# Pipeline pacing: wider skew between the adapter and FFN stages, later up/down loads, and a single reordered loop for the GPSIMD gathers and scatters

A Trainium2 kernel in raw Bass, reviewed for correctness before it was run.

## The reference

~~~python
import numpy as np
import jax
import jax.numpy as jnp
def _softmax(x, axis=-1):
    return jax.nn.softmax(x, axis=axis)
def _gelu(x):
    return jax.nn.gelu(x, approximate=True)
def _silu(x):
    return jax.nn.silu(x)
def _sigmoid(x):
    return jax.nn.sigmoid(x)
def _layernorm(x, axis=-1, eps=1e-05):
    m = jnp.mean(x, axis=axis, keepdims=True)
    v = jnp.var(x, axis=axis, keepdims=True)
    return (x - m) / jnp.sqrt(v + eps)
def _scatter_add(tgt, idx, src, axis=0):
    return tgt.at[idx].add(src)
def _segment_sum(src, seg, n):
    return jax.ops.segment_sum(src, seg, n)
kernel_name = 'mk_adaln_ffn_d1_seqx_r4_86e2f0'
def setup_inputs(seed: int=0):
    np.random.seed(seed)
    _w = jnp.asarray
    def _rec_inputs():
        import jax
        import jax.numpy as jnp
        _rk = jax.random.key(seed)
        x = -7.109e-05 + 0.9999 * jax.random.normal(jax.random.fold_in(_rk, 1), (8, 256, 1024), jnp.float32)
        _lenS = 256 - jax.random.randint(jax.random.fold_in(_rk, 7), (8,), 0, max(1, 256 // 4) + 1, jnp.int32)
        _lenS2 = 256 - jax.random.randint(jax.random.fold_in(_rk, 8), (8,), 0, max(1, 256 // 4) + 1, jnp.int32)
        itok_B_0_15 = jax.random.randint(jax.random.fold_in(_rk, 11), (8,), 0, 16, jnp.int32)
        return (x, itok_B_0_15)
    x, itok_B_0_15 = _rec_inputs()
    def _L0_cond_setup():
        import jax, jax.numpy as jnp
        import numpy as np
        MAX_LORAS = 16
        IN, OUT = (1024, 1024)
        B, S = (8, 512)
        key = jax.random.key(seed)
        k1, k2, k3 = jax.random.split(key, 3)
        x = jax.random.normal(k1, (B, S, IN), dtype=jnp.float32)
        adapter_ids = jax.random.randint(k2, (B,), 0, MAX_LORAS)
        weight = jax.random.normal(k3, (MAX_LORAS, OUT, IN), dtype=jnp.float32) * 0.02
        return {'x': x, 'adapter_ids': adapter_ids, 'weight': weight}
    _L0_cond_all = _L0_cond_setup()
    _L0_cond_in = {k: v for k, v in _L0_cond_all.items() if k in ('weight',)}
    del _L0_cond_all
    def _L0_ffn_setup():
        import jax, jax.numpy as jnp
        import numpy as np
        B, L, H, Dh, M = (4, 512, 16, 64, 256)
        D = H * Dh
        key = jax.random.key(seed)
        kx, ku, kd, kp = jax.random.split(key, 4)
        x = jax.random.normal(kx, (B, L, D), dtype=jnp.float32)
        up = jax.random.normal(ku, (H, Dh, M), dtype=jnp.float32)
        down = jax.random.normal(kd, (H, M, Dh), dtype=jnp.float32)
        perm = jax.random.permutation(kp, D)
        return {'x': x, 'up': up, 'down': down, 'perm': perm}
    _L0_ffn_all = _L0_ffn_setup()
    _L0_ffn_in = {k: v for k, v in _L0_ffn_all.items() if k in ('up', 'down', 'perm')}
    del _L0_ffn_all
    return {'x': x, 'itok_B_0_15': itok_B_0_15, 'L0_cond_weight': _L0_cond_in['weight'], 'L0_ffn_up': _L0_ffn_in['up'], 'L0_ffn_down': _L0_ffn_in['down'], 'L0_ffn_perm': _L0_ffn_in['perm']}
def reference(x, itok_B_0_15, L0_cond_weight, L0_ffn_up, L0_ffn_down, L0_ffn_perm):
    import jax
    import jax.numpy as jnp
    def _L0_cond_ref(x, adapter_ids, weight):
        import jax, jax.numpy as jnp
        import numpy as np
        MAX_LORAS = 16
        IN, OUT = (1024, 1024)
        B, S = (8, 512)
        w = weight[adapter_ids]
        return jnp.einsum('bsi,boi->bso', x, w)
    def _L0_ffn_ref(x, up, down, perm):
        import jax, jax.numpy as jnp
        import numpy as np
        B, L, H, Dh, M = (4, 512, 16, 64, 256)
        D = H * Dh
        b, l, Dm = x.shape
        h, d = (up.shape[0], up.shape[1])
        unperm = jnp.argsort(perm)
        t = x.reshape(b * l, Dm)
        t = t[:, perm]
        t = t.reshape(b * l, h, d)
        t = jnp.einsum('bhd,hdm->bhm', t, up)
        t = jax.nn.gelu(t, approximate=False)
        t = jnp.einsum('bhm,hmd->bhd', t, down)
        t = t.reshape(b * l, h * d)
        t = t[:, unperm]
        out = t.reshape(b, l, Dm)
        return out
    x = x + _L0_ffn_ref(_L0_cond_ref(x, itok_B_0_15, L0_cond_weight), L0_ffn_up, L0_ffn_down, L0_ffn_perm)
    return x
_drawn_inputs = setup_inputs
def setup_inputs(seed=0):
    import zlib
    import numpy as np
    out = dict(_drawn_inputs(seed))
    spreads = {}
    factors = {}
    for name, (base, spread) in spreads.items():
        noise = np.random.default_rng([zlib.crc32(name.encode()), seed]).standard_normal(out[name].shape)
        drawn = base * np.exp(spread * noise) if base else spread * noise
        out[name] = jnp.asarray(drawn.astype(out[name].dtype))
    for name, factor in factors.items():
        out[name] = (out[name] * factor).astype(out[name].dtype)
    return out
~~~

## The kernel before

This version passed the check below.

~~~python
from contextlib import ExitStack
import numpy as np
import concourse.bass as bass
from concourse import mybir
F32 = mybir.dt.float32
F32R = mybir.dt.float32r
I32 = mybir.dt.int32
ALU = mybir.AluOpType
ACT = mybir.ActivationFunctionType
P = 128
B, S, D = 8, 256, 1024
NW = 16
H, DH, M = 16, 64, 256
KT = D // P
OU = 256
OT = OU // P
LPB = D // OU
BC = 2
CH = B // BC
TOK = BC * S
LU = BC * LPB
FU = H // 2
MT = M // P
HALF = KT // 2
NL = B * LPB
NF = CH * FU
FIRST = [(0, 1), (1, 3), (3, 5), (5, KT)]
PIECES = len(FIRST)
X_BY_ACT = 2
WARM = 4
WRAW, WS, XS = 4, 2, 2
YS, TG, SS, HS, XR = 4, 6, 2, 2, 10
SKEW = 11
STEPS = NF + SKEW
UP_STEPS = (7, 8)
UP_HEADS = FU // len(UP_STEPS)
UP_AFTER, DOWN_AFTER = 5, 6
ROWS_AHEAD, LAG = 3, 5
def build(nc, x_cols, x_rows, w, up, down, perm, ids, out_rows):
    y_rows = nc.dram_tensor("y_rows", [CH * D, TOK], F32, kind="Internal").ap()
    ctx = ExitStack()
    with ctx:
        def sb(name, shape, dt):
            return ctx.enter_context(nc.sbuf_tensor(name, shape, dt))
        def pb(name, shape):
            return ctx.enter_context(nc.psum_tensor(name, shape, F32))
        def sem(name):
            return ctx.enter_context(nc.semaphore(name))
        ones = sb("ones", [P, TOK], F32)
        idx = sb("idx", [P, CH, FU], I32)
        w_raw = sb("w_raw", [P, WRAW, KT, OU], F32)
        w_hi = sb("w_hi", [P, WS, KT, OU], F32R)
        w_lo = sb("w_lo", [P, WS, KT, OU], F32R)
        x_raw = sb("x_raw", [P, KT, S], F32)
        x_hi = sb("x_hi", [P, XS, KT, S], F32R)
        x_lo = sb("x_lo", [P, XS, KT, S], F32R)
        up_hi = sb("up_hi", [P, FU, M], F32R)
        up_lo = sb("up_lo", [P, FU, M], F32R)
        down_sb = sb("down_sb", [P, H, MT, DH], F32)
        y_out = sb("y_out", [P, YS, OT, S], F32)
        t_raw = sb("t_raw", [P, TG, TOK], F32)
        t_hi = sb("t_hi", [P, SS, TOK], F32R)
        t_lo = sb("t_lo", [P, SS, TOK], F32R)
        hidden = sb("hidden", [P, HS, MT, 2, TOK], F32)
        rows = sb("rows", [P, XR, TOK], F32)
        up_raw = hidden[:, 0, :, :, :].rearrange("p m h t -> p (m h t)").rearrange("p (f m) -> p f m", f=FU)
        ps_y = [pb(f"ps_y{i}", [P, OT, S]) for i in range(2)]
        ps_up = [pb(f"ps_up{m}", [P, 2, TOK]) for m in range(MT)]
        ps_dn = [pb(f"ps_dn{i}", [P, TOK]) for i in range(2)]
        perm_in = sem("perm_in")
        first_w_in = [sem(f"first_w_in{n}") for n in range(PIECES)]
        first_x_in = [sem(f"first_x_in{n}") for n in range(PIECES)]
        second_w_in = [sem(f"second_w_in{n}") for n in range(2)]
        w_in = [sem(f"w_in{i}") for i in range(WRAW)]
        x_in = sem("x_in")
        up_in = sem("up_in")
        down_in = sem("down_in")
        y_parked = [sem(f"y_parked{i}") for i in range(YS)]
        t_in = [sem(f"t_in{i}") for i in range(TG)]
        rows_in = [sem(f"rows_in{i}") for i in range(XR)]
        out_written = [sem(f"out_written{i}") for i in range(XR)]
        ones_set = sem("ones_set")
        first_w_hi = sem("first_w_hi")
        first_w_lo = sem("first_w_lo")
        first_x_hi = sem("first_x_hi")
        first_x_lo = sem("first_x_lo")
        idx_ready = sem("idx_ready")
        w_hi_done = sem("w_hi_done")
        w_lo_done = sem("w_lo_done")
        x_hi_done = sem("x_hi_done")
        x_lo_done = sem("x_lo_done")
        up_hi_done = sem("up_hi_done")
        up_lo_done = sem("up_lo_done")
        lora_done = sem("lora_done")
        y_copied = sem("y_copied")
        t_hi_done = sem("t_hi_done")
        t_lo_done = sem("t_lo_done")
        up_done = sem("up_done")
        gelu_done = sem("gelu_done")
        down_done = sem("down_done")
        added = sem("added")
        block = ctx.enter_context(nc.Block(no_gpsimd_drain=True))
        def lora_of(n):
            return n if n < NL else None
        def ffn_of(n):
            return n - SKEW if n >= SKEW else None
        def w_landed(g):
            return 16 * (g // WRAW + (g % WRAW > 1))
        @block.sync
        def _(sp):
            def adapter_of(b):
                return sp.value_load(ids[0:1, b:b + 1], min_val=0, max_val=NW - 1)
            def w_rows(adapter, i, k):
                return w[bass.ds(adapter * LPB + i, 1), :, k, :].rearrange("a p k o -> (a p) k o")
            def load_w(g, adapter):
                if g == WRAW:
                    sp.wait_ge(first_w_lo, PIECES)
                elif g > WRAW:
                    sp.wait_ge(w_lo_done, 2 * (g - WRAW))
                sp.dma_start(w_raw[:, g % WRAW, :, :], w_rows(adapter, g % LPB, slice(0, KT))).then_inc(w_in[g % WRAW], 16)
            def load_x(b):
                if b == 1:
                    sp.wait_ge(first_x_lo, PIECES)
                else:
                    sp.wait_ge(x_lo_done, b - 1)
                sp.dma_start(x_raw[:, :, :], x_cols[b, :, :, :]).then_inc(x_in, 16)
            adapter = adapter_of(0)
            for n in range(PIECES):
                k = slice(*FIRST[n])
                sp.dma_start(w_raw[:, 0, k, :], w_rows(adapter, 0, k)).then_inc(first_w_in[n], 16)
                if n + 1 >= X_BY_ACT and n + 1 < PIECES:
                    k = slice(*FIRST[n + 1])
                    sp.dma_start(x_raw[:, k, :], x_cols[0, :, k, :]).then_inc(first_x_in[n + 1], 16)
            for n in range(2):
                k = slice(n * HALF, (n + 1) * HALF)
                sp.dma_start(w_raw[:, 1, k, :], w_rows(adapter, 1, k)).then_inc(second_w_in[n], 16)
            for g in range(2, NL):
                if g % LPB == 0:
                    adapter = adapter_of(g // LPB)
                load_w(g, adapter)
                if g % LPB == 3 and g // LPB + 1 < B:
                    load_x(g // LPB + 1)
                if g == UP_AFTER:
                    sp.dma_start(up_raw[:, :, :], up).then_inc(up_in, 16)
                if g == DOWN_AFTER:
                    sp.dma_start(down_sb[:, :, :, :], down).then_inc(down_in, 16)
        @block.gpsimd
        def _(pool):
            pool.dma_start(idx[:, 0, :], perm).then_inc(perm_in, 16)
            pool.wait_ge(perm_in, 16)
            for chunk in range(1, CH):
                nc.gpsimd.tensor_scalar(idx[:, chunk, :], idx[:, 0, :], D * chunk, None, ALU.add).then_inc(idx_ready, 1)
            pool.wait_ge(idx_ready, CH - 1)
            def rows_of(f):
                return bass.IndirectOffsetOnAxis(ap=idx[:, f // FU, f % FU:f % FU + 1], axis=0)
            def gather_t(f):
                chunk = f // FU
                if f % FU == 0:
                    for s in range(YS):
                        pool.wait_ge(y_parked[s], 16 * (LU // YS) * (chunk + 1))
                if f >= TG:
                    pool.wait_ge(t_lo_done, f - TG + 1)
                nc.gpsimd.indirect_dma_start(t_raw[:, f % TG, :], None, y_rows[0:D * (chunk + 1), :],
                                             rows_of(f)).then_inc(t_in[f % TG], 16)
            def gather_rows(f):
                if f >= XR:
                    pool.wait_ge(out_written[f % XR], 16 * (f // XR))
                nc.gpsimd.indirect_dma_start(rows[:, f % XR, :], None, x_rows, rows_of(f)).then_inc(rows_in[f % XR], 16)
            def scatter(f):
                pool.wait_ge(added, f + 1)
                nc.gpsimd.indirect_dma_start(out_rows, rows_of(f), rows[:, f % XR, :], None).then_inc(out_written[f % XR], 16)
            pool.wait_ge(lora_done, LU - 2)
            for f in range(ROWS_AHEAD):
                gather_rows(f)
            for f in range(NF):
                gather_t(f)
                if f + ROWS_AHEAD < NF:
                    gather_rows(f + ROWS_AHEAD)
                if f >= LAG:
                    scatter(f - LAG)
            for f in range(NF - LAG, NF):
                scatter(f)
            for s in range(XR):
                pool.wait_ge(out_written[s], 16 * ((NF - 1 - s) // XR + 1))
        @block.scalar
        def _(act):
            def w_high(g):
                if g == 1:
                    act.wait_ge(second_w_in[0], 16)
                else:
                    act.wait_ge(w_in[g % WRAW], w_landed(g))
                if g >= WS:
                    act.wait_ge(lora_done, g - WS + 1)
                for n in range(2):
                    k = slice(n * HALF, (n + 1) * HALF)
                    if g == 1 and n == 1:
                        act.wait_ge(second_w_in[1], 16)
                    nc.scalar.activation(w_hi[:, g % WS, k, :], w_raw[:, g % WRAW, k, :], ACT.Copy).then_inc(w_hi_done, 1)
            def x_high(b):
                act.wait_ge(x_in, 16 * b)
                if b >= XS:
                    act.wait_ge(lora_done, LPB * (b - XS + 1))
                nc.scalar.activation(x_hi[:, b % XS, :, :], x_raw[:, :, :], ACT.Copy).then_inc(x_hi_done, 1)
            def up_high(n):
                f = slice(n * UP_HEADS, (n + 1) * UP_HEADS)
                act.wait_ge(up_in, 16)
                nc.scalar.activation(up_hi[:, f, :], up_raw[:, f, :], ACT.Copy).then_inc(up_hi_done, 1)
            def y_copy(g):
                act.wait_ge(lora_done, g + 1)
                if g >= YS:
                    act.wait_ge(y_parked[g % YS], 16 * (g // YS))
                if g == 0:
                    nc.scalar.activation(y_out[:, 0, 0, :], ps_y[0][:, 0, :], ACT.Copy)
                    nc.scalar.activation(y_out[:, 0, 1, :], ps_dn[0][:, 0:S], ACT.Copy).then_inc(y_copied, 1)
                else:
                    nc.scalar.activation(y_out[:, g % YS, :, :], ps_y[g % 2][:, :, :], ACT.Copy).then_inc(y_copied, 1)
            def y_park(g):
                row = (g // LU) * D + (g % LPB) * OU
                tok = (g // LPB % BC) * S
                act.wait_ge(y_copied, g + 1)
                act.dma_start(y_rows[row:row + OU, tok:tok + S].rearrange("(o p) s -> p o s", o=OT),
                              y_out[:, g % YS, :, :]).then_inc(y_parked[g % YS], 16)
            def t_high(f):
                act.wait_ge(t_in[f % TG], 16 * (f // TG + 1))
                if f >= SS:
                    act.wait_ge(up_done, MT * (f - SS + 1))
                nc.scalar.activation(t_hi[:, f % SS, :], t_raw[:, f % TG, :], ACT.Copy).then_inc(t_hi_done, 1)
            def gelu(f):
                if f == 0:
                    act.wait_ge(up_lo_done, len(UP_STEPS))
                if f >= HS:
                    act.wait_ge(down_done, f - HS + 1)
                for m in range(MT):
                    act.wait_ge(up_done, MT * f + m + 1)
                    nc.scalar.activation(hidden[:, f % HS, m, :, :], ps_up[m][:, :, :], ACT.Gelu).then_inc(gelu_done, 1)
            for n in range(X_BY_ACT):
                k = slice(*FIRST[n])
                act.dma_start(x_raw[:, k, :], x_cols[0, :, k, :]).then_inc(first_x_in[n], 16)
            def first_x_high(n):
                k = slice(*FIRST[n])
                act.wait_ge(first_x_in[n], 16)
                nc.scalar.activation(x_hi[:, 0, k, :], x_raw[:, k, :], ACT.Copy).then_inc(first_x_hi, 1)
            def first_w_high(n):
                k = slice(*FIRST[n])
                act.wait_ge(first_w_in[n], 16)
                nc.scalar.activation(w_hi[:, 0, k, :], w_raw[:, 0, k, :], ACT.Copy).then_inc(first_w_hi, 1)
            for n in range(X_BY_ACT):
                first_x_high(n)
            first_w_high(0)
            for n in range(1, PIECES):
                if n >= X_BY_ACT:
                    first_x_high(n)
                first_w_high(n)
            for n in range(STEPS):
                g, f = lora_of(n), ffn_of(n)
                if g is not None:
                    if g + 1 < NL:
                        w_high(g + 1)
                    if g % LPB == 1 and g // LPB + 1 < B:
                        x_high(g // LPB + 1)
                    if g in UP_STEPS:
                        up_high(UP_STEPS.index(g))
                if n + 1 == SKEW:
                    t_high(0)
                elif f is not None and f + 1 < NF:
                    t_high(f + 1)
                if g is not None:
                    y_copy(g)
                    y_park(g)
                if f is not None:
                    gelu(f)
        @block.vector
        def _(dve):
            def w_low(g):
                for n in range(2):
                    k = slice(n * HALF, (n + 1) * HALF)
                    dve.wait_ge(w_hi_done, 2 * (g - 1) + n + 1)
                    nc.vector.tensor_tensor(w_lo[:, g % WS, k, :], w_raw[:, g % WRAW, k, :],
                                            w_hi[:, g % WS, k, :].bitcast(F32), ALU.subtract).then_inc(w_lo_done, 1)
            def x_low(b):
                dve.wait_ge(x_hi_done, b)
                nc.vector.tensor_tensor(x_lo[:, b % XS, :, :], x_raw[:, :, :], x_hi[:, b % XS, :, :].bitcast(F32),
                                        ALU.subtract).then_inc(x_lo_done, 1)
            def up_low(n):
                f = slice(n * UP_HEADS, (n + 1) * UP_HEADS)
                dve.wait_ge(up_hi_done, n + 1)
                nc.vector.tensor_tensor(up_lo[:, f, :], up_raw[:, f, :], up_hi[:, f, :].bitcast(F32),
                                        ALU.subtract).then_inc(up_lo_done, 1)
            def t_low(f):
                dve.wait_ge(t_hi_done, f + 1)
                nc.vector.tensor_tensor(t_lo[:, f % SS, :], t_raw[:, f % TG, :], t_hi[:, f % SS, :].bitcast(F32),
                                        ALU.subtract).then_inc(t_lo_done, 1)
            def add_x(f):
                dve.wait_ge(rows_in[f % XR], 16 * (f // XR + 1))
                dve.wait_ge(down_done, f + 1)
                nc.vector.tensor_tensor(rows[:, f % XR, :], ps_dn[f % 2][:, :], rows[:, f % XR, :], ALU.add).then_inc(added, 1)
            def first_x_low(n):
                k = slice(*FIRST[n])
                dve.wait_ge(first_x_hi, n + 1)
                nc.vector.tensor_tensor(x_lo[:, 0, k, :], x_raw[:, k, :], x_hi[:, 0, k, :].bitcast(F32),
                                        ALU.subtract).then_inc(first_x_lo, 1)
            def first_w_low(n):
                k = slice(*FIRST[n])
                dve.wait_ge(first_w_hi, n + 1)
                nc.vector.tensor_tensor(w_lo[:, 0, k, :], w_raw[:, 0, k, :], w_hi[:, 0, k, :].bitcast(F32),
                                        ALU.subtract).then_inc(first_w_lo, 1)
            nc.vector.memset(ones[:, :], 1.0).then_inc(ones_set, 1)
            for n in range(X_BY_ACT):
                first_x_low(n)
            first_w_low(0)
            for n in range(1, PIECES):
                if n >= X_BY_ACT:
                    first_x_low(n)
                first_w_low(n)
            for n in range(STEPS):
                g, f = lora_of(n), ffn_of(n)
                if f is not None and f > 1:
                    add_x(f - 2)
                if g is not None:
                    if g + 1 < NL:
                        w_low(g + 1)
                    if g % LPB == 1 and g // LPB + 1 < B:
                        x_low(g // LPB + 1)
                    if g in UP_STEPS:
                        up_low(UP_STEPS.index(g))
                if n + 1 == SKEW:
                    t_low(0)
                elif f is not None and f + 1 < NF:
                    t_low(f + 1)
            add_x(NF - 2)
            add_x(NF - 1)
        @block.tensor
        def _(pe):
            def warm():
                pe.wait_ge(ones_set, 1)
                for n in range(WARM):
                    nc.tensor.matmul(ps_up[0][:, 0, :], ones[:, 0:P], ones[:, :], start=True, stop=True)
            def first_lora_unit():
                accs = (ps_y[0][:, 0, :], ps_dn[0][:, 0:S])
                for n in range(PIECES):
                    ks = range(*FIRST[n])
                    pe.wait_ge(first_x_hi, n + 1)
                    pe.wait_ge(first_w_hi, n + 1)
                    for o, acc in enumerate(accs):
                        col = slice(o * P, (o + 1) * P)
                        for k in ks:
                            nc.tensor.matmul(acc, w_hi[:, 0, k, col], x_hi[:, 0, k, :], start=(k == 0), stop=False)
                    pe.wait_ge(first_x_lo, n + 1)
                    pe.wait_ge(first_w_lo, n + 1)
                    for o, acc in enumerate(accs):
                        col = slice(o * P, (o + 1) * P)
                        for k in ks:
                            nc.tensor.matmul(acc, w_hi[:, 0, k, col], x_lo[:, 0, k, :], start=False, stop=False)
                            last = nc.tensor.matmul(acc, w_lo[:, 0, k, col], x_hi[:, 0, k, :], start=False, stop=(k == KT - 1))
                last.then_inc(lora_done, 1)
            def lora_unit(g):
                b, ws = g // LPB, g % WS
                xs = b % XS
                if g % LPB == 0:
                    pe.wait_ge(x_lo_done, b)
                if g >= 2:
                    pe.wait_ge(y_copied, g - 1)
                for o in range(OT):
                    col = slice(o * P, (o + 1) * P)
                    acc = ps_y[g % 2][:, o, :]
                    for k in range(KT):
                        if o == 0 and k % HALF == 0:
                            pe.wait_ge(w_lo_done, 2 * (g - 1) + k // HALF + 1)
                        nc.tensor.matmul(acc, w_hi[:, ws, k, col], x_hi[:, xs, k, :], start=(k == 0), stop=False)
                        nc.tensor.matmul(acc, w_hi[:, ws, k, col], x_lo[:, xs, k, :], start=False, stop=False)
                        last = nc.tensor.matmul(acc, w_lo[:, ws, k, col], x_hi[:, xs, k, :], start=False, stop=(k == KT - 1))
                last.then_inc(lora_done, 1)
            def up_unit(f):
                if f == 0:
                    pe.wait_ge(up_lo_done, len(UP_STEPS))
                pe.wait_ge(t_lo_done, f + 1)
                ts = f % SS
                for m in range(MT):
                    col = slice(m * P, (m + 1) * P)
                    if f > 0:
                        pe.wait_ge(gelu_done, MT * (f - 1) + m + 1)
                    for h in range(2):
                        own = slice(h * DH, (h + 1) * DH)
                        nc.tensor.matmul(ps_up[m][:, h, :], up_hi[own, f % FU, col], t_hi[own, ts, :], start=True, stop=False)
                    for h in range(2):
                        own = slice(h * DH, (h + 1) * DH)
                        nc.tensor.matmul(ps_up[m][:, h, :], up_hi[own, f % FU, col], t_lo[own, ts, :], start=False, stop=False)
                    for h in range(2):
                        own = slice(h * DH, (h + 1) * DH)
                        last = nc.tensor.matmul(ps_up[m][:, h, :], up_lo[own, f % FU, col], t_hi[own, ts, :], start=False, stop=True)
                    last.then_inc(up_done, 1)
            def down_unit(f):
                if f == 0:
                    pe.wait_ge(down_in, 16)
                if f > 1:
                    pe.wait_ge(added, f - 1)
                for m in range(MT):
                    pe.wait_ge(gelu_done, MT * f + m + 1)
                    for h in range(2):
                        last = nc.tensor.matmul(ps_dn[f % 2][h * DH:(h + 1) * DH, :], down_sb[:, 2 * (f % FU) + h, m, :],
                                                hidden[:, f % HS, m, h, :], start=(m == 0), stop=(m == MT - 1))
                last.then_inc(down_done, 1)
            warm()
            for n in range(STEPS):
                g, f = lora_of(n), ffn_of(n)
                if g == 0:
                    first_lora_unit()
                elif g is not None:
                    lora_unit(g)
                if f is not None:
                    up_unit(f)
                    if f > 0:
                        down_unit(f - 1)
            down_unit(NF - 1)
def kernel(x, itok_B_0_15, L0_cond_weight, L0_ffn_up, L0_ffn_down, L0_ffn_perm):
    import concourse.bacc as bacc
    from concourse.bass_utils import run_bass_kernel_spmd
    x, w = np.asarray(x), np.asarray(L0_cond_weight)
    up, down = np.asarray(L0_ffn_up), np.asarray(L0_ffn_down)
    perm, ids = np.asarray(L0_ffn_perm), np.asarray(itok_B_0_15)
    arrays = {
        "x_cols": x.reshape(B, S, KT, P).transpose(0, 3, 2, 1),
        "x_rows": x.reshape(CH, BC, S, D).transpose(0, 3, 1, 2).reshape(CH * D, TOK),
        "w": w.reshape(NW * LPB, OU, KT, P).transpose(0, 3, 2, 1),
        "up": up.reshape(FU, 2, DH, M).transpose(1, 2, 0, 3).reshape(P, FU, M),
        "down": down.reshape(H, MT, P, DH).transpose(2, 0, 1, 3),
        "perm": perm.reshape(FU, P).T,
        "ids": ids.reshape(1, B),
    }
    arrays = {n: np.ascontiguousarray(a) for n, a in arrays.items()}
    nc = bacc.Bacc("TRN2", target_bir_lowering=False, num_devices=1)
    aps = [nc.dram_tensor(n, a.shape, mybir.dt.from_np(a.dtype), kind="ExternalInput").ap() for n, a in arrays.items()]
    out = nc.dram_tensor("out_rows", [CH * D, TOK], F32, kind="ExternalOutput").ap()
    build(nc, *aps, out)
    got = run_bass_kernel_spmd(nc, [arrays], core_ids=[0]).results[0]["out_rows"]
    return got.reshape(CH, D, BC, S).transpose(0, 2, 3, 1).reshape(B, S, D)
~~~

## The change

The change gives the FFN stage more slack behind the adapter matmuls by raising `SKEW` to 13, and moves the loads of `up` and `down` and the splits of `up` later to match. The GPSIMD queue becomes one software-pipelined loop that starts at a negative index. Each trip scatters a finished unit, gathers `t` rows four units ahead and gathers residual `x` rows six units ahead. The aim is to have gathered data on chip well before ScalarE and VectorE need it, while each scatter is issued soon after its add.

~~~diff
--- before.py
+++ after.py
@@ -29,14 +29,14 @@
 X_BY_ACT = 2
 WARM = 4
 WRAW, WS, XS = 4, 2, 2
 YS, TG, SS, HS, XR = 4, 6, 2, 2, 10
-SKEW = 11
+SKEW = 13
 STEPS = NF + SKEW
-UP_STEPS = (7, 8)
+UP_STEPS = (9, 10)
 UP_HEADS = FU // len(UP_STEPS)
-UP_AFTER, DOWN_AFTER = 5, 6
-ROWS_AHEAD, LAG = 3, 5
+UP_AFTER, DOWN_AFTER = 7, 9
+T_AHEAD, ROWS_AHEAD, LAG = 4, 6, 3
 def build(nc, x_cols, x_rows, w, up, down, perm, ids, out_rows):
     y_rows = nc.dram_tensor("y_rows", [CH * D, TOK], F32, kind="Internal").ap()
     ctx = ExitStack()
     with ctx:
@@ -168,19 +168,15 @@
                 nc.gpsimd.indirect_dma_start(rows[:, f % XR, :], None, x_rows, rows_of(f)).then_inc(rows_in[f % XR], 16)
             def scatter(f):
                 pool.wait_ge(added, f + 1)
                 nc.gpsimd.indirect_dma_start(out_rows, rows_of(f), rows[:, f % XR, :], None).then_inc(out_written[f % XR], 16)
-            pool.wait_ge(lora_done, LU - 2)
-            for f in range(ROWS_AHEAD):
-                gather_rows(f)
-            for f in range(NF):
-                gather_t(f)
-                if f + ROWS_AHEAD < NF:
+            for f in range(-T_AHEAD, NF + LAG):
+                if 0 <= f - LAG:
+                    scatter(f - LAG)
+                if f + T_AHEAD < NF:
+                    gather_t(f + T_AHEAD)
+                if 0 <= f + ROWS_AHEAD - 2 and f + ROWS_AHEAD < NF:
                     gather_rows(f + ROWS_AHEAD)
-                if f >= LAG:
-                    scatter(f - LAG)
-            for f in range(NF - LAG, NF):
-                scatter(f)
             for s in range(XR):
                 pool.wait_ge(out_written[s], 16 * ((NF - 1 - s) // XR + 1))
         @block.scalar
         def _(act):
~~~

## The check

The check is the build for the chip, then a run in the instruction-level simulator with its race detector on. The run must end, and the outputs must be finite and agree with the reference within bounds. The ways it can end:

A. it passes
B. a data race: two accesses to the same memory (SBUF, PSUM or DRAM) that nothing orders, a PSUM bank conflict among them
C. a semaphore race: a wait that different increments can meet, or an increment or clear that is not ordered with a wait and can change what the wait sees
D. deadlock or hang: instructions wait on each other for ever, whether the build finds the cycle, the simulator stops, or the run times out
E. NaN or inf turns up in an output or on the way
F. wrong values: finite, but they differ from the reference by more than the check allows
G. a read of memory that was never written or still holds another tile's data, or an access out of bounds
H. the build refuses the kernel: no space, an operand or instruction that the hardware rules do not allow, or a check of the builder such as low-precision accumulation
I. the chip stops the program with an error

## The review, before the run

**Least trusted place: the index coverage of the new GPSIMD loop.** The constants are `T_AHEAD, ROWS_AHEAD, LAG = 4, 6, 3` and `NF` = 32. The loop `for f in range(-T_AHEAD, NF + LAG)` therefore runs f = -4..34.
- `scatter(f - LAG)` runs for f = 3..34, giving units 0..31. Complete.
- `gather_t(f + T_AHEAD)` runs for f = -4..27, giving units 0..31. Complete.
- `gather_rows(f + ROWS_AHEAD)` is guarded by `0 <= f + ROWS_AHEAD - 2`, which is f >= -4 and so always true here. The first trip gathers unit 2 and the last (f = 25) gathers unit 31. Units 0 and 1 are never gathered.

The old prologue `for f in range(ROWS_AHEAD): gather_rows(f)` covered the first units. It is deleted, and nothing else calls `gather_rows`.

**Consequence, with semaphore values.**
- VectorE reaches `add_x(0)` at step n = 15 (f = 2) and executes `dve.wait_ge(rows_in[f % XR], 16 * (f // XR + 1))`, which is `rows_in[0]` >= 16.
- Only units 0, 10, 20 and 30 increment `rows_in[0]`. Unit 0 is missing, so unit 10 would have to supply the count.
- Unit 10 belongs to trip f = 4. In trip f = 3 GPSIMD first executes `scatter(0)`, which waits for `added` >= 1. Only `add_x(0)` can give that first increment.
- By then GPSIMD has gathered rows 2..8, which touch `rows_in[2]`..`rows_in[8]` only. `rows_in[0]` stays at 0.
- `gather_rows(10)` would itself wait for `out_written[0]` >= 16, which also needs `scatter(0)`.

VectorE waits for GPSIMD and GPSIMD waits for VectorE. VectorE never issues `w_low(16)`, so TensorE stops in `lora_unit(16)` on `w_lo_done`. ScalarE and SP then run dry. This is the unsatisfiable set of semaphore waits that the Trainium skill's "Debugging Trainium Hangs" lists among the causes of a hang.

**Could something fail sooner?**
- `rows`: slots 2..8 are filled once each before the stall. Slots 0 and 1 are never read, because the wait blocks first. No uninitialised read occurs.
- `t_raw`: `gather_t(6)` reuses slot 0 under `t_lo_done` >= 1. `t_low(0)` follows `t_high(0)` through `t_hi_done`, so both readers are finished.
- `y_rows`: `gather_t(0)` waits for all four `y_parked` semaphores at 32, which means units 0..7 have landed. Later parks write rows from 1024 up, while chunk 0 reads `y_rows[0:D]`. There is no overlap.
- `y_parked` counts: `y_copy(8)` waits for 32 on slot 0 before the third park on that slot, so increments of different parks do not mix.
- Dropping `pool.wait_ge(lora_done, LU - 2)` is harmless. `x_rows` is an input, and `rows` has no other user that early.
- `idx` is covered by `perm_in` and `idx_ready` before any gather.
- `up_raw` aliases hidden slot 0. It is loaded after `load_w(7)` and split at steps 9 and 10. The first GELU is at step 13 and waits `up_lo_done` >= 2.
- `down_sb` is loaded at g = 9, and `down_unit(0)` waits `down_in`.
- SP reaches the `up` load without depending on step 9: `load_w(7)` needs `w_lo_done` >= 6 and `load_x(2)` needs `x_lo_done` >= 1.
- `SKEW` = 13: `t_high(0)` at step 12 needs parks from steps 0..7, so the skew adds no cycle.
- PSUM: `ps_dn[0]` is copied out in `y_copy(0)` at step 0 and reused by `down_unit(0)` at step 14. The `ps_up` order through `gelu_done` is unchanged.
- Shapes, dtypes, SBUF sizes and the hi/lo numerics are the same as in the version that passed.

Every earlier access is ordered, so the run should reach step 15 cleanly and stop there.

Chances: A 1%, B 1%, C 1%, D 95%, E 0%, F 1%, G 1%, H 0%, I 0%.

Forecast: D.

## The result

The version deadlocked.

~~~text
DeadlockException: Deadlock detected!
simulate(): machine quiescent with 40 timeline(s) still parked — deadlock:
  core 0 I-1048: parked on SemWait { wait: SyncWait { sync_type: semaphore, id: 160, ant_name: Some("lora_done"), wait_mode: sem_ge_imm, wait_value: Some(17), wait_reg: None }, receive_overhead_ns: 4 }
  core 0 I-1516: parked on SemWait { wait: SyncWait { sync_type: semaphore, id: 128, ant_name: Some("rows_in0"), wait_mode: sem_ge_imm, wait_value: Some(16), wait_reg: None }, receive_overhead_ns: 11 }
  core 0 I-2637: parked on DeviceAcquire { device: Engine { engine: PE, component: WAIT_STAGE }, role: OTHER, parts: DeviceParts { mask: 65535, mode: 0 } }
  core 0 I-2637: parked on SemWait { wait: SyncWait { sync_type: semaphore, id: 155, ant_name: Some("w_lo_done"), wait_mode: sem_ge_imm, wait_value: Some(31), wait_reg: None }, receive_overhead_ns: 29 }
  core 0 I-2638: parked on DeviceAcquire { device: Engine { engine: PE, component: WAIT_STAGE }, role: OTHER, parts: DeviceParts { mask: 65535, mode: 0 } }
  core 0 I-2639: parked on DeviceAcquire { device: Engine { engine: PE, component: WAIT_STAGE }, role: OTHER, parts: DeviceParts { mask: 65535, mode: 0 } }
  core 0 I-2640: parked on DeviceAcquire { device: Engine { engine: PE, component: WAIT_STAGE }, role: OTHER, parts: DeviceParts { mask: 65535, mode: 0 } }
  core 0 I-2641: parked on DeviceAcquire { device: Engine { engine: PE, component: WAIT_STAGE }, role: OTHER, parts: DeviceParts { mask: 65535, mode: 0 } }
  core 0 I-2642: parked on DeviceAcquire { device: Engine { engine: PE, component: WAIT_STAGE }, role: OTHER, parts: DeviceParts { mask: 65535, mode: 0 } }
  core 0 I-2643: parked on DeviceAcquire { device: Engine { engine: PE, component: WAIT_STAGE }, role: OTHER, parts: DeviceParts { mask: 65535, mode: 0 } }
  core 0 I-2644: parked on DeviceAcquire { device: Engine { engine: PE, component: WAIT_STAGE }, role: OTHER, parts: DeviceParts { mask: 65535, mode: 0 } }
  core 0 I-2652: parked on DeviceAcquire { device: Engine { engine: PE, component: WAIT_STAGE },
~~~

## The repair

A later version passed the same check. Against the failing version:

~~~diff
--- before.py
+++ after.py
@@ -169,12 +169,12 @@
             def scatter(f):
                 pool.wait_ge(added, f + 1)
                 nc.gpsimd.indirect_dma_start(out_rows, rows_of(f), rows[:, f % XR, :], None).then_inc(out_written[f % XR], 16)
-            for f in range(-T_AHEAD, NF + LAG):
-                if 0 <= f - LAG:
+            for f in range(-ROWS_AHEAD, NF + LAG):
+                if f >= LAG:
                     scatter(f - LAG)
-                if f + T_AHEAD < NF:
+                if 0 <= f + T_AHEAD < NF:
                     gather_t(f + T_AHEAD)
-                if 0 <= f + ROWS_AHEAD - 2 and f + ROWS_AHEAD < NF:
+                if f + ROWS_AHEAD < NF:
                     gather_rows(f + ROWS_AHEAD)
             for s in range(XR):
                 pool.wait_ge(out_written[s], 16 * ((NF - 1 - s) // XR + 1))
~~~

## Why

**The fault.** The new GPSIMD loop never gathers the residual rows of units 0 and 1. The responsible lines are `for f in range(-T_AHEAD, NF + LAG):` and `if 0 <= f + ROWS_AHEAD - 2 and f + ROWS_AHEAD < NF:`.

With `T_AHEAD` = 4 and `ROWS_AHEAD` = 6, the first trip is f = -4 and calls `gather_rows(2)`. The lower guard means f >= -4, so it never excludes anything. The old prologue that gathered the first units was removed.

**Counts.** Units 0, 10, 20 and 30 use `rows_in[0]`. Three gathers remain and supply 48. `add_x(30)` would need 64, so the semaphore is short in any order of execution. `rows_in[1]` is short in the same way.

**Code order and the stall.**
- VectorE: `add_x(0)` opens step n = 15 and waits `rows_in[0]` >= 16. `w_low(16)` comes later in that step.
- GPSIMD: trips f = -4..2 gather rows 2..8. Trip f = 3 opens with `scatter(0)`, which waits `added` >= 1. The first increment left for `rows_in[0]` is `gather_rows(10)`, in trip f = 4.

VectorE waits for a gather that stands behind `scatter(0)`, and `scatter(0)` waits for the add that VectorE has not issued.

**The message.**
- `rows_in0` at 16 is `add_x(0)`.
- `w_lo_done` at 31 is `lora_unit(16)`: 2 * 15 + 0 + 1. `w_low(15)` brought the count to 30, and `w_low(16)` is behind the add.
- `lora_done` at 17 is ScalarE in `y_copy(16)`.
- The `WAIT_STAGE` entries are TensorE instructions parked on that engine's wait stage.

**The repair.** Two edits are needed together. Starting at `-ROWS_AHEAD` makes f + 6 begin at 0. Dropping `0 <= f + ROWS_AHEAD - 2` lets trips f = -6 and -5 gather units 0 and 1. With the old start, dropping the guard changes nothing. With the new start, the old guard would still skip both units.

`if 0 <= f + T_AHEAD < NF:` becomes necessary because of the earlier start: without it, trips -6 and -5 would call `gather_t(-2)` and `gather_t(-1)`. Writing `f >= LAG` for `0 <= f - LAG` is only a respelling.

This is a cure. All 32 units are now gathered, which restores the missing increments and the missing data. No wait was loosened, and the repaired version passed. It leaves `SKEW`, `UP_STEPS`, `UP_AFTER`, `DOWN_AFTER` and the removed `lora_done` wait on GPSIMD as the change made them, so none of those caused the hang.

**Not settled.** The list is cut off, so the GPSIMD wait on `added` is not in the printed part; it follows from the code.

## On a chip

The same program would hang on a chip, because no instruction that can still run raises `rows_in[0]` to 16. This rests on the code's own counts and on the Trainium skill's "Debugging Trainium Hangs", which names unsatisfiable semaphore waits as a cause of kernel hangs; no chip run is shown.

## The review in hindsight

The review was right, in both letter and cause. The deciding step was to evaluate each call in the new loop at its first and last trip: "The first trip gathers unit 2 and the last (f = 25) gathers unit 31. Units 0 and 1 are never gathered."

It then did not stop at "unit 0 is missing" but asked whether unit 10, which shares the slot's semaphore, could meet the wait. Placing `scatter(0)` in trip f = 3 ahead of `gather_rows(10)` in trip f = 4 closed that way out. This fixed the place of the stall at `add_x(0)`. Had unit 10 been able to meet that wait, `add_x(0)` would have added unit 10's rows, and the short count would still have stopped a later add.

The predicted stop in `lora_unit(16)` on `w_lo_done` is the one the tool printed with value 31. A shorter proof was also available: adding up all increments of `rows_in[0]` gives 48 against a final wait of 64.

## What to carry to other kernels

When a prologue, a steady loop and an epilogue are folded into one loop with offsets, work out the first and last index of every call separately. With units counted from 0 and no prologue left, the start must be no later than minus the largest look-ahead, and each stage whose index would be negative on the early trips needs its own lower guard. Then add up the increments of each slot's semaphore over the whole run and compare them with the last wait on it. Where an index is skipped, check whether a later user of the same slot can meet the wait, and what stands in front of it on its queue.
